# A change to a kernel

A Trainium2 kernel in raw Bass. Each change is traced through the code before it is run; then its result is given, and at the end why.

## The inputs

From the reference program:

~~~python
kernel_name = 'mk_vit_tower_d2_tok_img256_r4_cf2a62'
~~~

The reference program's inputs, by name, type and shape:

~~~text
x: float32 [4, 64, 64, 64]
L0_tok_qkv_w: float32 [192, 64]
L0_tok_qkv_b: float32 [192]
L0_tok_proj_w: float32 [64, 64]
L0_tok_proj_b: float32 [64]
L0_attn_W_qkv: float32 [192, 64]
L0_attn_W_proj: float32 [64, 64]
L0_attn_b_proj: float32 [64]
L0_attn_temperature: float32 [1]
L0_ffn_route_id: int32 [64]
L0_ffn_Wi: float32 [128, 64]
L0_ffn_bi: float32 [128]
L0_ffn_Wr: float32 [2, 16, 128, 128]
L0_ffn_br: float32 [2, 16, 128]
L0_ffn_Ws: float32 [2, 1, 128, 128]
L0_ffn_bs: float32 [2, 1, 128]
L0_ffn_Wo: float32 [64, 128]
L0_ffn_bo: float32 [64]
L1_attn_Wqkv: float32 [64, 192]
L1_attn_bqkv: float32 [192]
L1_ffn_weight: float32 [1, 8, 64, 64]
L1_ffn_proj_w: float32 [8, 64]
L1_ffn_proj_b: float32 [8]
L1_ffn_scale: float32 [1, 1, 64]
~~~

## The kernel

This version passes the check below. Parts that the changes do not touch are left out, as marked.

~~~python
from contextlib import ExitStack
import numpy as np
import concourse.bass as bass
from concourse import mybir
F32 = mybir.dt.float32
BF16 = mybir.dt.bfloat16
I32 = mybir.dt.int32
ALU = mybir.AluOpType
ACT = mybir.ActivationFunctionType
AX = mybir.AxisListType
P = 128
B, H, W, C = 4, 64, 64, 64
NH, HD = 8, 8
TOK = B * H * W
TILES = TOK // P
WIN = 8
QP = 4
NQ = QP * QP
HALF = 3
# ... lines 20 to 26 stand in the diff
TINY = 2.0 ** -126
HID, NEXP, NLAY = 128, 16, 2
NG = 8
EPS = 1e-5
ALPHA = 0.99
STRIPS = H // QP
# ... lines 33 to 38 stand in the diff
    ch = np.arange(C)
    half = HD // 2
    freq = (1.0 / 10000.0 ** (np.arange(0, half, 2, dtype=np.float32) / half)).astype(np.float32)
    _, use, d = head_rows()
    f = freq[(d % half) // 2]
# ... lines 44 to 54 left out
    row = np.arange(P)
    t["q_mask"] = ((row % C // HD)[:, None] == np.arange(NH)[None, :]).astype(np.float32)
    t["ones_h"] = np.broadcast_to(np.arange(4)[:, None] == np.arange(32)[None, :] // HD, (P, 4, 32)).astype(np.float32)
    keys = np.zeros((2, C, 8, KS, KS), np.float32)
    for x in range(2):
        for n in range(8):
            keys[x, HOT[x] + n, n] = 1
# ... lines 62 to 74 stand in the diff
    mask[:, 32 + KS:32 + 2 * KS] = np.where(far, BIG, 0.0)[:, None, None, :]
    for x in range(2):
        mask[x, EDGE[x]] = BIG
    mask = mask.reshape(P, P)
# ... lines 79 to 94 left out
def build(nc, a, out):
    ctx = ExitStack()
    with ctx:
        def sb(name, shape, dt=F32):
            return ctx.enter_context(nc.sbuf_tensor(name, shape, dt))
        def sem(name):
            return ctx.enter_context(nc.semaphore(name))
        bank = {n: ctx.enter_context(nc.psum_tensor("ps_" + n, [P, 512], F32)) for n in ("T", "J1", "AV", "OT")}
# ... lines 103 to 106 left out
        ident = sb("ident", [P, P])
# ... lines 108 to 115 left out
        w_kq2, w_v2, w_p2, bias2 = sb("w_kq2", [P, P]), sb("w_v2", [P, C]), sb("w_p2", [P, 4, C]), sb("bias2", [P, C])
        temp = sb("temp", [P, 1])
# ... lines 118 to 124 left out
        spread_f, spread = sb("spread_f", [P, 4 * P]), sb("spread", [P, 4 * P], BF16)
        lane_sum_f, lane_sum = sb("lane_sum_f", [P, 32]), sb("lane_sum", [P, 2, 32], BF16)
# ... lines 127 to 133 stand in the diff
        prob1, rec1, aT1 = sb("prob1", [P, 4, 512]), sb("rec1", [P, 256]), sb("aT1", [P, 512])
# ... lines 135 to 151 stand in the diff
        hidT = sb("hidT", [P, 3, 256])
        w_exp = sb("w_exp", [P, NLAY, HID + 1])
# ... lines 154 to 156 left out
        gates, xg = sb("gates", [P, 256]), sb("xg", [P, 1024], BF16)
        sgn = prob1[:, :, :].bitcast(BF16)
# ... lines 159 to 168 stand in the diff
        s_w = sem("weights_loaded")
        s_later = sem("later_weights_loaded")
# ... lines 171 to 182 left out
        def times(count, most=None):
            if isinstance(count, int):
                return max(min(count, most) if most else count, 0) + 1
            return count + 1
        s_settled = sem("settled")
        def settle(eng):
            eng.sem_inc(s_settled, 1)
        T1 = named("tok", "x_in", "xT_ps", "xT_sb", "qk_ps", "rope_mul", "rope", "k_ps", "k_sb", "v_ps", "v_sb", "max_ps", "max_done", "top_ps", "top_sb",
                   "scores", "exp_done", "av_done", "rec_done", "attn_out", "proj", "h_done")
        T2 = named("loc", "q_in", "k_in", "edge_in0", "edge_in1", "v_in0", "v_in1", "q_block", "k_patch", "max_ps", "max_done", "maxT", "negmax",
                   "scores", "exp_done", "av_done", "rec_done", "attn_out", "proj", "h_done")
        L = named("pre", "stats", "mv", "veps", "rstd", "xn", "xT_ps", "xT_sb", "kq_ps", "v_ps", "k_sb", "q_sb", "v_sb", "stored0", "stored1",
                  "padded", "biased")
# ... lines 196 to 208 left out
        def rows_of(x):
            return slice(C * x, C * (x + 1))
# ... lines 211 to 226 left out
            return ring(k - 1 if k < 6 else k, par)
        def strips_ahead(eng, front, strip):
# ... lines 229 to 239 stand in the diff
            with eng.Fori(1, NT // 2 - end) as j:
                part(j, 0)
                part(j, 1)
            for j in range(NT // 2 - end, NT // 2):
                part(j, 0)
                part(j, 1)
        def after(j, par):
            return (j, 1) if par == 0 else (j + 1, 0)
        def before(j, par):
            return (j, 0) if par == 1 else (j - 1, 1)
        NT = TOK // 512
        NS = TOK // 256
        block = ctx.enter_context(nc.Block())
        @block.sync
        def _(sp):
# ... lines 255 to 267 left out
            def x_in(i):
                sp.wait_ge(T1["xT_ps"], times(i))
                sp.dma_start(xin[:, :, :], x_v[:, bass.ds(i * 4, 4), :]).then_inc(T1["x_in"], 16)
# ... lines 271 to 273 left out
            for dst, src in loads:
                sp.dma_start(dst, src).then_inc(s_w, 16)
            for n, (dst, src) in enumerate(later):
                sp.dma_start(dst, src).then_inc(s_later, 16)
                if n % 8 == 7 and n < 24:
                    x_in(n // 8 + 1)
            with sp.Fori(4, NT) as i:
# ... lines 281 to 338 stand in the diff
                sp.wait_ge(FF["hid_sb"], times(i * 3))
                settle(sp)
                e = sp.value_load(route_x[0:1, bass.ds(i, 1)], min_val=0, max_val=NEXP)
                sp.dma_start(w_exp[:, :, :], experts[:, :, bass.ds(e, 1), :].rearrange("p l a n -> p l (a n)")).then_inc(FF["w_in"], 16)
            def store(i):
                sp.wait_ge(BN["y"], times(i + 1))
                settle(sp)
                sp.dma_start(o_v[:, bass.ds(i * 2, 2), :], yo[:, :, :]).then_inc(BN["stored"], 16)
# ... lines 347 to 365 left out
        def _(gp):
# ... lines 367 to 372 left out
            for stage in (T2, L):
                for signal in stage.values():
                    gp.sem_inc(signal, 1)
            for n, (dst, value) in enumerate(fills):
                if n:
                    gp.wait_ge(s_const, n)
                gp.memset(dst, value).then_inc(s_const, 1)
            gp.wait_ge(s_const, NCONST)
            gp.wait_ge(s_later, 16 * NLATER)
            gp.tensor_tensor(shared[:, :, 0:HID], shared[:, :, 0:HID],
                             ident[:, :].rearrange("p (a n) -> p a n", a=1).broadcast_to((P, NLAY, P)), ALU.add).then_inc(s_shared, 1)
            gp.wait_ge(s_shared, 1)
            for l in range(NLAY):
                if l:
                    gp.wait_ge(s_prep, l)
# ... lines 388 to 407 stand in the diff
                settle(gp)
                gp.tensor_tensor(q_block[:, par, :].rearrange("c (p h q) -> c p h q", h=NH, q=NQ),
                                 q_st[:, :].rearrange("c (p a q) -> c p a q", a=1, q=NQ).broadcast_to((P, 8, NH, NQ)),
                                 q_mask[:, :].rearrange("c (a h e) -> c a h e", a=1, e=1).broadcast_to((P, 8, NH, NQ)),
# ... lines 412 to 421 stand in the diff
            gp.memset(tile_b[PARTS:P, :, :], 0.0).then_inc(s_clear, 1)
            gp.wait_ge(s_clear, 2)
            def strips(j, par):
# ... lines 425 to 427 left out
                if e is not None:
                    inv_std("ffn", FF, e)
                    gp.wait_ge(FF["xn"], times((e + 1) * 2))
                    settle(gp)
                    gp.tensor_tensor(h[:, bass.ds(e * 2, 2), :], h[:, bass.ds(e * 2, 2), :],
                                     b_o[:, :].rearrange("p (a c) -> p a c", a=1).broadcast_to((P, 2, C)), ALU.add).then_inc(FF["biased"], 1)
# ... lines 434 to 437 left out
        def _(pe):
            def turn(src, width, n, q, k):
                settle(pe)
                for t in range(n):
                    mm = pe.transpose(bank["T"][0:width, t * P:(t + 1) * P], src(t), ident[:, :])
                mm.then_inc(q[k], 1)
            pe.sem_inc(T2["scores"], CREDIT)
            pe.sem_inc(T2["av_done"], CREDIT)
# ... lines 446 to 493 left out
            def tok_scores(i, par):
                pe.wait_ge(T1["top_sb"], times(i + 1))
                settle(pe)
                for g in range(2):
                    for p in range(4):
                        for e in range(2):
                            at = slice((p * 2 + e) * NKT, (p * 2 + e + 1) * NKT)
# ... lines 501 to 511 left out
            def tok_values(i, par):
# ... lines 513 to 520 left out
                for p in range(4):
                    for e in range(2):
                        for j in range(4):
                            at = slice((p * 2 + e) * NKT, (p * 2 + e + 1) * NKT)
# ... lines 525 to 527 left out
            def tok_project(i):
# ... lines 529 to 531 left out
                for y in range(4):
                    for y2 in range(2):
                        for ab in range(2):
                            at = 32 * (2 * y2 + ab)
# ... lines 536 to 538 left out
            def tok(j, par):
                i = j * 2 + par
                last = isinstance(i, int)
# ... lines 542 to 562 left out
            pairs(pe, tok)
# ... lines 564 to 594 stand in the diff
                n = 4 * NKL
                for x in range(2):
                    pe.matmul(m_loc[x][:, 0:n], top_half(q_rows[rows_of(x), :]), top_half(key_rows[rows_of(x), par, g * n:(g + 1) * n]), start=True, stop=False)
                for u in range(4):
                    for x in range(2):
                        at = 4 * g + u
# ... lines 601 to 607 stand in the diff
            def scores(j, par, g):
# ... lines 609 to 613 left out
                for u in range(4):
                    for x in range(2):
                        at = 4 * g + u
                        pe.matmul(s_loc[x][0:NKL, u * P:(u + 1) * P], top_half(key_rows[rows_of(x), par, at * NKL:(at + 1) * NKL]), mT[rows_of(x), par, :],
                                  start=True, stop=False)
                    for x in range(2):
                        at = 4 * g + u
                        mm = pe.matmul(s_loc[x][0:NKL, u * P:(u + 1) * P], key_patch[rows_of(x), par, at * NKL:(at + 1) * NKL],
                                       q_block[rows_of(x), par, at * P:(at + 1) * P], start=False, stop=True)
                mm.then_inc(T2["scores"], 1)
            def values(j, par, g):
                i = j * 2 + par
# ... lines 626 to 631 stand in the diff
                attn = bank["AV"][:, :].rearrange("m (a r p c) -> m p a r c", a=4, r=QP, c=QP)
                for hd in range(4):
                    for x in range(2):
                        for e in range(2):
                            m = slice(32 * (2 * x + e), 32 * (2 * x + e + 1))
                            at = prob1[0:NKL, 2 * g + x, :].rearrange("k (p h r c) -> k h p r c", p=4, h=NH, r=QP)[:, 4 * e + hd, :, :, :]
                            pe.matmul(sums[m, 4 * g:4 * g + 4, :, :], ones_h[0:NKL, hd, :], at, start=hd == 0, stop=hd == 3)
                for u in range(4):
                    for x in range(2):
                        for e in range(2):
                            m = slice(32 * (2 * x + e), 32 * (2 * x + e + 1))
# ... lines 643 to 649 stand in the diff
                for t in range(2):
                    for a4 in range(4):
                        for r in (2 * t, 2 * t + 1):
                            for x in range(2):
                                at = C * (r % 2) + 32 * x
                                mm = pe.matmul(bank["J1"][at:at + 32, t * C:(t + 1) * C], aT1[rows_of(x), a4 * P + 32 * r:a4 * P + 32 * (r + 1)],
# ... lines 656 to 681 stand in the diff
                turns = min(max(j, 0), NSTRIP + 3) if isinstance(j, int) else j
                def weights(k, half, d):
                    settle(pe)
                    for oh in range(2):
                        for a in range(2):
                            at = (2 * (k % 2) + a) * 4 + k // 2
                            mm = pe.matmul(d[:, a * 512 + oh * 256:a * 512 + (oh + 1) * 256], w_parts[:, at, oh, :, :].rearrange("r i o -> r (i o)"),
                                           x_parts[half][:, at * 256:(at + 1) * 256], start=True, stop=True)
                    mm.then_inc(BN["w_ps"], 1)
# ... lines 691 to 840 left out
        def _(act):
# ... lines 842 to 852 left out
            def tok_v(i, par):
                act.wait_ge(T1["v_ps"], times(i + 1))
                act.wait_ge(T1["av_done"], times(i - 1))
                for ab in range(2):
                    for e in range(2):
                        m = slice(C * ab, C * (ab + 1))
                        at = HD * (2 * e + ab)
                        act.activation(v_tok[par][m, :, 4 * e:4 * e + 4, at:at + HD],
                                       bank["T"][m, 0:256].rearrange("k (p h d) -> k p h d", p=4, d=HD)[:, :, 4 * e:4 * e + 4, :], ACT.Copy).then_inc(T1["v_sb"], 1)
            def tok(j, par):
                i = j * 2 + par
                last = isinstance(i, int)
                act.wait_ge(T1["top_ps"], times(i + 1))
                act.activation(top1_T[:, :], s_tok[3][:, 0:P], ACT.Copy, scale=-1.0).then_inc(T1["top_sb"], 1)
                act.wait_ge(T1["av_done"], times(i))
                for n in range(4):
                    act.wait_ge(T1["scores"], times(i * 2 + n // 2 + 1))
# ... lines 870 to 878 left out
            tok_turned(1)
# ... lines 880 to 913 stand in the diff
            def strips(j, par):
# ... lines 915 to 921 left out
                if p is not None:
                    act.wait_ge(BN["y_part"], times(p * 4 + 4))
                    act.wait_ge(BN["y_ps"], times(p))
                    act.activation(ysum[:, :], bank["AV"][:, 0:256], ACT.Copy).then_inc(BN["ysum"], 1)
                if f is not None or g is not None:
                    act.wait_ge(FF["xT_ps"], times(j))
                    act.activation(xfgT[:, :], bank["T"][:, 0:256], ACT.Copy).then_inc(FF["xT_sb"], 1)
# ... lines 929 to 956 left out
        def _(dve):
            def moments(name, q, i, src):
                stats, mv, veps, _ = ln_sb[name]
                n = stats.shape[1]
                for t in range(n):
                    dve.bn_stats(stats[:, t, :], src(t)).then_inc(q["stats"], 1)
                for t in range(n):
                    dve.wait_ge(q["stats"], times(i * n + t + 1))
                    settle(dve)
                    dve.bn_aggr(mv[:, t, :], stats[:, t, :]).then_inc(q["mv"], 1)
                dve.wait_ge(q["mv"], times((i + 1) * n))
                dve.tensor_scalar(veps[:, :], mv[:, :, 1], EPS, None, ALU.add).then_inc(q["veps"], 1)
            def normalize(name, q, i, src, dst, turned, count):
                _, mv, _, rstd = ln_sb[name]
                dve.wait_ge(q["rstd"], times(i + 1))
                dve.wait_ge(turned, times(count))
                for t in range(mv.shape[1]):
                    s = src(t)
                    d = dst(t)
                    if len(d.shape) == 3:
                        s = s.rearrange("p (a c) -> p a c", a=1).broadcast_to((P, 2, C))
                    dve.tensor_scalar(d, s, mv[:, t, 0:1], rstd[:, t:t + 1], ALU.subtract, ALU.mult).then_inc(q["xn"], 1)
            def rows(t0, n):
                return h[:, bass.ds(t0, n), :]
            def row(t0):
                return lambda t: h[:, bass.ds(t0 + t, 1), :].rearrange("p a c -> p (a c)")
# ... lines 983 to 1001 left out
                dve.tensor_tensor(t_cos[:, :], bank["T"][:, :], cos[:, :], ALU.mult).then_inc(T1["rope_mul"], 1)
                dve.tensor_tensor(t_sin[:, :], bank["J1"][:, :], sin[:, :], ALU.mult).then_inc(T1["rope_mul"], 1)
# ... lines 1004 to 1009 left out
                dve.tensor_tensor(rows(i * 4, 4), bank["OT"][:, 0:256].rearrange("p (t c) -> p t c", t=4),
                                  bias1[:, :].rearrange("p (a c) -> p a c", a=1).broadcast_to((P, 4, C)), ALU.add).then_inc(T1["h_done"], 1)
# ... lines 1012 to 1024 left out
            def tok(j, par):
                i = j * 2 + par
                last = isinstance(i, int)
# ... lines 1028 to 1035 left out
            tok_max(0)
            tok_rope(1, 1)
# ... lines 1038 to 1063 stand in the diff
                for x in range(2):
                    dve.tensor_reduce(m_sb[:, C * x + HOT[x] + 4 * g:C * x + HOT[x] + 4 * g + 4], m_loc[x][:, 0:4 * NKL].rearrange("p (u n) -> p u n", u=4),
                                      AX.X, ALU.max).then_inc(T2["max_done"], 1)
            def weigh(i):
                dve.wait_ge(T2["av_done"], credited((i + 1) * 2))
                dve.reciprocal(rec2[:, :], bank["OT"][:, 0:P]).then_inc(T2["rec_done"], 1)
                dve.wait_ge(T2["rec_done"], times(i + 1))
                dve.wait_ge(T2["proj"], times(i))
# ... lines 1072 to 1090 stand in the diff
            dve.wait_ge(T2["h_done"], times(NS))
            def add_rows(i, ps, q):
                dve.tensor_tensor(rows(i * 2, 2), bank[ps][:, 0:128].rearrange("p (t c) -> p t c", t=2), rows(i * 2, 2), ALU.add).then_inc(q["h_done"], 1)
            def gate_weights(j):
                if j == 0:
                    dve.tensor_copy(spread[:, :], spread_f[:, :]).then_inc(s_placed, 1)
                    dve.tensor_copy(lane_sum[:, 0, :], lane_sum_f[:, :]).then_inc(s_placed, 1)
                    dve.tensor_scalar(lane_sum[:, 1, :], lane_sum_f[:, :], 1.0 / TINY, None, ALU.mult).then_inc(s_placed, 1)
# ... lines 1099 to 1102 left out
                    dve.tensor_copy(w_high, w_bin).then_inc(s_placed, 1)
                    dve.wait_ge(s_placed, 4)
                    dve.tensor_tensor(w_rest, w_bin, w_high, ALU.subtract).then_inc(s_placed, 1)
# ... lines 1106 to 1135 left out
                    dve.tensor_scalar(gates[:, :], bank["T"][:, 0:256], b_gate[:, 0:1], 0.0, ALU.add, ALU.is_gt).then_inc(BN["gates"], 1)
                if b is not None:
                    dve.wait_ge(RT["out_ps"], times(b + 1))
                    dve.tensor_tensor(rows(b * 2, 2), bank["OT"][:, 256:384].rearrange("p (t c) -> p t c", t=2), rows(b * 2, 2), ALU.add).then_inc(RT["h_done"], 1)
# ... lines 1140 to 1150 left out
                    dve.tensor_tensor(ud3[:, :], bank["OT"][:, 0:256], decay_q[:, :], ALU.mult).then_inc(RT["ud"], 1)
# ... lines 1152 to 1154 left out
                    dve.tensor_tensor(ys[:, :, :], bank["T"][:, 256:256 + 2 * C].rearrange("p (t c) -> p t c", t=2),
                                      scale_bc[:, :].rearrange("p (a c) -> p a c", a=1).broadcast_to((P, 2, C)), ALU.mult).then_inc(BN["ys"], 1)
# ... lines 1157 to 1171 left out
                    dve.tensor_tensor(sd3[:, :, :], bank["OT"][:, 0:256].rearrange("p (t n) -> p t n", t=2),
                                      decay[:, :].rearrange("p (a n) -> p a n", a=1).broadcast_to((P, 2, P)), ALU.mult).then_inc(RT["sd"], 1)
# ... lines 1174 to 1181 left out
                    dve.tensor_tensor(rows(f * 2, 2), bank["J1"][:, 0:128].rearrange("p (t c) -> p t c", t=2), rows(f * 2, 2), ALU.add).then_inc(FF["h_done"], 1)
# ... lines 1183 to 1189 left out
NSTRIP = TOK // 256
# ... lines 1191 to 1193 left out
def kernel(x, L0_tok_qkv_w, L0_tok_qkv_b, L0_tok_proj_w, L0_tok_proj_b, L0_attn_W_qkv, L0_attn_W_proj, L0_attn_b_proj,
# ... lines 1195 to 1203 left out
    order = C * (use // 2) + (4 * (use % 2) + j) * HD + d
# ... lines 1205 to 1243 left out
~~~

## The check

Each version is built for the chip and then run in the instruction-level simulator with its race detector on. The run must end, and the outputs must be finite and agree with the reference within bounds. A version can fail by a data race, a semaphore race, a deadlock, NaN or inf, wrong values, a read of memory that it has not written, or a refusal by the build. The simulator fills memory that was never written with NaN and refuses most reads of bytes that still belong to an earlier tile.

## Change 1, to the kernel above

~~~diff
--- before.py
+++ after.py
@@ -20,7 +20,10 @@
 KS = QP + 2 * HALF
 NKL = KS * KS
 NKT = WIN * WIN
-PW = W + 2 * HALF
+PR = H + 2 * HALF
+NC = W // QP + 2
+ROW = QP * NC
+LEAD = 5
 EDGE = (C - 1, 0)
 HOT = (0, 1)
 BIG = 1.0e9
@@ -33,6 +36,11 @@
 def head_rows():
     r = np.arange(P)
     return r // 32, r % 32 // HD, r % HD
+def key_order():
+    order = []
+    for b, steps in ((1, (0, 1, 2)), (2, (0, 1, 2)), (0, (1, 2)), (3, (0, 1))):
+        order += [r * KS + QP * step + b - 1 for r in range(KS) for step in steps]
+    return order
 def shape_tables():
     t = {}
     t["ident"] = np.eye(P, dtype=np.float32)
@@ -62,13 +70,14 @@
     for k in range(KS):
         keys[:, 32 + k, :, k, :] = 1
         keys[:, 32 + KS + k, :, :, k] = 1
-    t["key_rows"] = keys.reshape(P, 8 * NKL)
+    order = key_order()
+    t["key_rows"] = keys.reshape(P, 8, NKL)[:, :, order].reshape(P, 8 * NKL)
     edge = np.zeros((STRIPS, 2, 8, KS, KS), np.float32)
     edge[:, 0, 0, :, :HALF] = 1
     edge[:, 1, 7, :, KS - HALF:] = 1
     edge[0, :, :, :HALF, :] = 1
     edge[STRIPS - 1, :, :, KS - HALF:, :] = 1
-    t["edge"] = edge.reshape(STRIPS, 2, 8 * NKL)
+    t["edge"] = edge.reshape(STRIPS, 2, 8, NKL)[:, :, :, order].reshape(STRIPS, 2, 8 * NKL)
     far = np.abs(np.arange(KS)[:, None] - HALF - np.arange(QP)[None, :]) > HALF
     mask = np.zeros((2, C, NH, QP, QP), np.float32)
     mask[:, 32:32 + KS] = np.where(far, BIG, 0.0)[:, None, :, None]
@@ -127,7 +136,7 @@
         half_sum_f, half_sum, scale_bc = sb("half_sum_f", [P, C]), sb("half_sum", [P, C], BF16), sb("scale_bc", [P, C])
         route_i, route_f, route_ok, route_x = sb("route_i", [1, 64], I32), sb("route_f", [1, 64]), sb("route_ok", [1, 64]), sb("route_x", [1, 64], I32)
         minus_half = sb("minus_half", [P, 4])
-        zeros = sb("zeros", [C, HALF * PW])
+        zeros = sb("zeros", [C, 4 * C])
         xin = sb("xin", [P, 4, C])
         xT = sb("xT", [P, 512])
         t_cos, t_sin, rot = sb("t_cos", [P, 512]), sb("t_sin", [P, 512]), sb("rot", [P, 2, 512])
@@ -135,17 +144,17 @@
         top1, top1_T = sb("top1", [P, 4, 32]), sb("top1_T", [P, P], BF16)
         tile_a, tile_b = sb("tile_a", [P, 2, 1024]), sb("tile_b", [P, 2, 1024])
         q_block, v_patch = tile_a, tile_b[0:NKL, :, :].rearrange("k a (p c) -> k a p c", c=C)
-        key_st, key_patch, key_rows = sb("key_st", [P, KS * PW]), sb("key_patch", [P, 2, 8 * NKL]), sb("key_rows", [P, 2, 8 * NKL])
+        key_st, key_patch, key_rows = sb("key_st", [P, KS * ROW]), sb("key_patch", [P, 2, 8 * NKL]), sb("key_rows", [P, 2, 8 * NKL])
         q_st = sb("q_st", [P, P])
         m_sb, mT = sb("m_sb", [P, P]), sb("mT", [P, 2, P], BF16)
         rec2 = sb("rec2", [P, P])
         rstd_warm = sb("table_warm", [P, 1])
-        xn = sb("xn", [P, 4, C])
-        xnp = sb("xnp", [P, 2, 512])
-        kpad, q_sb, v_sb = sb("kpad", [C, 2, WIN * PW]), sb("q_sb", [P, 2, 512]), sb("v_sb", [P, 2, 4, C])
+        xn = sb("xn", [P, 2, C])
+        xnp = sb("xnp", [P, 2, 256])
+        kpad, q_sb, v_sb = sb("kpad", [C, 2, QP * ROW]), sb("q_sb", [P, 2, 256]), sb("v_sb", [P, 2, 2, C])
         xfgT, xrT = sb("xfgT", [P, 256]), sb("xrT", [P, 256])
         ln_sb = {}
-        for n, t in (("pre", 4), ("ffn", 2), ("ret", 2), ("bin", 2)):
+        for n, t in (("pre", 2), ("ffn", 2), ("ret", 2), ("bin", 2)):
             ln_sb[n] = (sb("stats_" + n, [P, t, 6]), sb("mv_" + n, [P, t, 2]), sb("veps_" + n, [P, t]), sb("rstd_" + n, [P, t]))
         xn_fg, xn_r = sb("xn_fg", [P, 2, P]), sb("xn_r", [P, 2, P])
         keep = sb("keep", [P, 2, NSTRIP])
@@ -159,10 +168,10 @@
         x_parts = [tile_a[:, :, :].rearrange("p a n -> p (a n)").bitcast(BF16), tile_b[:, :, :].rearrange("p a n -> p (a n)").bitcast(BF16)]
         PARTS = 96
         w_bin, w_rest = key_patch[0:PARTS, :, :].rearrange("p a n -> p (a n)")[:, 0:1024], key_rows[0:PARTS, :, :].rearrange("p a n -> p (a n)")[:, 0:1024]
-        w_high, w_mid, w_sel = rot[0:PARTS, 0, :].bitcast(BF16), rot[0:PARTS, 1, :].bitcast(BF16), q_sb[0:PARTS, 0, :].bitcast(BF16)
+        w_high, w_mid, w_sel = rot[0:PARTS, 0, :].bitcast(BF16), rot[0:PARTS, 1, :].bitcast(BF16), q_sb[0:PARTS, :, :].rearrange("p a n -> p (a n)").bitcast(BF16)
         ysum, ys, yo = sb("ysum", [P, 256], BF16), sb("ys", [P, 2, C]), sb("yo", [P, 2, C])
-        k_d = nc.dram_tensor("k_d", (B, C, PW * PW), F32, kind="Internal").ap()
-        v_d = nc.dram_tensor("v_d", (B, PW * PW, C), F32, kind="Internal").ap()
+        k_d = nc.dram_tensor("k_d", (B, C, PR * ROW), F32, kind="Internal").ap()
+        v_d = nc.dram_tensor("v_d", (B, PR * ROW, C), F32, kind="Internal").ap()
         q_d = nc.dram_tensor("q_d", (NSTRIP, P, P), F32, kind="Internal").ap()
         x_v = a["x"].rearrange("b (t y) w c -> (y w) (b t) c", y=2)
         o_v = out.rearrange("b (t p) c -> p (b t) c", p=P)
@@ -229,11 +238,20 @@
             front()
             strip(0, 0)
             strip(0, 1)
-            with eng.Fori(1, NSTRIP // 2 - 1) as j:
+            full = (NSTRIP - LEAD - 1) // 2
+            with eng.Fori(1, full) as j:
                 strip(j, 0)
                 strip(j, 1)
-            strip(NSTRIP // 2 - 1, 0)
-            strip(NSTRIP // 2 - 1, 1)
+            for j in range(full, NSTRIP // 2):
+                strip(j, 0)
+                strip(j, 1)
+        def ahead(j, par):
+            i = j * 2 + par
+            m = i + LEAD
+            return m if not isinstance(i, int) or m < NSTRIP else None
+        def made(j, par):
+            i = j * 2 + par
+            return min(i + LEAD + 1, NSTRIP) if isinstance(i, int) else i + LEAD + 1
         def pairs(eng, part, end=1):
             part(0, 0)
             part(0, 1)
@@ -281,58 +299,83 @@
                 x_in(i)
             sp.wait_ge(s_const, NCONST)
             for b in range(B):
-                for at in (0, (PW - HALF) * PW):
-                    sp.dma_start(k_d[b, :, at:at + HALF * PW], zeros[:, :]).then_inc(L["padded"], 16)
-                    sp.dma_start(v_d[b, at:at + HALF * PW, :].rearrange("n c -> (n c)").rearrange("(p n) -> p n", p=C), zeros[:, :]).then_inc(L["padded"], 16)
-                inner = v_d[b, HALF * PW:(PW - HALF) * PW, :].rearrange("(r w) c -> r w c", w=PW)
-                for at in (0, PW - HALF):
-                    sp.dma_start(inner[:, at:at + HALF, :], zeros[:, 0:HALF * C].rearrange("r (w c) -> r w c", c=C)).then_inc(L["padded"], 16)
-            def store_rows(b, w, par):
-                i = b * WIN + w
-                sp.wait_ge(L["k_sb"], times(i + 1))
+                for at in (0, (PR - HALF) * ROW):
+                    sp.dma_start(k_d[b, :, at:at + HALF * ROW], zeros[:, 0:HALF * ROW]).then_inc(L["padded"], 16)
+                    sp.dma_start(v_d[b, at:at + HALF * ROW, :].rearrange("n c -> (n c)").rearrange("(p n) -> p n", p=C), zeros[:, 0:HALF * ROW]).then_inc(L["padded"], 16)
+                inner = v_d[b, HALF * ROW:(PR - HALF) * ROW, :].rearrange("(p g n) c -> p g n c", g=QP, n=NC)
+                for at in (0, NC - 1):
+                    sp.dma_start(inner[:, :, at, :], zeros[:, :].rearrange("p (g c) -> p g c", c=C)).then_inc(L["padded"], 16)
+            def store_rows(b, s, m, par):
+                sp.wait_ge(L["k_sb"], times(m + 1))
                 settle(sp)
-                sp.dma_start(k_d[bass.ds(b, 1), :, bass.ds((w * WIN + HALF) * PW, WIN * PW)].rearrange("a c n -> (a c) n"),
+                sp.dma_start(k_d[bass.ds(b, 1), :, bass.ds((s * QP + HALF) * ROW, QP * ROW)].rearrange("a c n -> (a c) n"),
                              kpad[:, par, :]).then_inc(L["stored%d" % par], 16)
-                sp.wait_ge(L["q_sb"], times((i + 1) * 2))
+                sp.wait_ge(L["q_sb"], times(m + 1))
                 settle(sp)
-                sp.dma_start(q_d[bass.ds(i * 2, 2), :, :].rearrange("t (x c) n -> c (t x) n", c=C),
+                sp.dma_start(q_d[bass.ds(m, 1), :, :].rearrange("t (x c) n -> c (t x) n", c=C),
                              q_sb[C:P, par, :].rearrange("c (a n) -> c a n", n=P)).then_inc(L["stored%d" % par], 16)
-                sp.wait_ge(L["v_sb"], times(i + 1))
+                sp.wait_ge(L["v_sb"], times(m + 1))
                 settle(sp)
-                for y in range(2):
-                    dst = v_d[bass.ds(b, 1), bass.ds((w * WIN + HALF + y) * PW, 7 * PW), :].rearrange("a n c -> (a n) c")
-                    sp.dma_start(bass.AP(dst.tensor, dst.offset + HALF * C, [[C, W], [2 * PW * C, 4], [1, C]]),
-                                 v_sb[C * y:C * (y + 1), par, :, :]).then_inc(L["stored%d" % par], 16)
-            with sp.Fori(0, B) as b:
-                with sp.Fori(0, WIN // 2) as half:
-                    store_rows(b, half * 2, 0)
-                    store_rows(b, half * 2 + 1, 1)
-            for par in range(2):
-                sp.wait_ge(L["stored%d" % par], times(32 * NT))
-            sp.wait_ge(L["padded"], times(16 * 6 * B))
-            sp.wait_ge(T1["av_done"], times(NT))
-            def strip_in(b, s, par):
-                i = b * STRIPS + s
-                sp.wait_ge(T2["k_patch"], times(i))
+                for t in range(2):
+                    dst = v_d[bass.ds(b, 1), bass.ds((s * QP + HALF + 2 * t) * ROW, 2 * ROW), :].rearrange("a n c -> (a n) c")
+                    sp.dma_start(bass.AP(dst.tensor, dst.offset + C, [[NC * C, 2 * QP], [C, W // QP], [1, C]]),
+                                 v_sb[:, par, t, :]).then_inc(L["stored%d" % par], 16)
+            def stored(pair, par):
+                sp.wait_ge(L["stored%d" % par], times((pair + 1) * 64))
+            def keys_in(b, s, i):
+                sp.wait_ge(T2["k_patch"], times(i * 2))
                 settle(sp)
                 for x in range(2):
-                    n = KS * PW - 32 * x
-                    sp.dma_start(key_st[rows_of(x), 0:n], k_d[bass.ds(b, 1), :, bass.ds(s * (QP * PW) + 32 * x, n)].rearrange("a c n -> (a c) n")).then_inc(T2["k_in"], 16)
+                    n = KS * ROW - 8 * x
+                    sp.dma_start(key_st[rows_of(x), 0:n], k_d[bass.ds(b, 1), :, bass.ds(s * (QP * ROW) + 8 * x, n)].rearrange("a c n -> (a c) n")).then_inc(T2["k_in"], 16)
                 sp.wait_ge(T2["q_block"], times(i))
                 settle(sp)
                 sp.dma_start(q_st[:, :], q_d[bass.ds(i, 1), :, :].rearrange("a r n -> (a r) n")).then_inc(T2["q_in"], 16)
+            def edge_in(s, i, par):
                 sp.wait_ge(T2["scores"], credited((i - 1) * 2))
                 settle(sp)
                 sp.dma_start(key_rows[EDGE[0]:C + EDGE[1] + 1, par, :], a["edge"][bass.ds(s, 1), :, :].rearrange("a x n -> (a x) n")).then_inc(T2["edge_in%d" % par], 16)
+            def values_in(b, s, i, par):
                 sp.wait_ge(T2["av_done"], credited((i - 1) * 2))
                 settle(sp)
-                for r in range(KS):
-                    src = v_d[bass.ds(b, 1), bass.ds((s * QP + r) * PW, PW), :].rearrange("a n c -> (a n) c")
-                    sp.dma_start(v_patch[r * KS:(r + 1) * KS, par, :, :], bass.AP(src.tensor, src.offset, [[C, KS], [QP * C, 16], [1, C]])).then_inc(T2["v_in%d" % par], 16)
-            with sp.Fori(0, B) as b:
-                with sp.Fori(0, STRIPS // 2) as pair:
-                    strip_in(b, pair * 2, 0)
-                    strip_in(b, pair * 2 + 1, 1)
+                at = 0
+                for column, first, steps in ((1, 0, 3), (2, 0, 3), (0, 1, 2), (3, 0, 2)):
+                    src = v_d[bass.ds(b, 1), bass.ds(s * (QP * ROW) + column * NC + first, NC), :].rearrange("a n c -> (a n) c")
+                    sp.dma_start(v_patch[at:at + KS * steps, par, :, :].rearrange("k a c -> k (a c)"),
+                                 bass.AP(src.tensor, src.offset, [[ROW * C, KS], [C, steps], [1, (W // QP) * C]])).then_inc(T2["v_in%d" % par], 16)
+                    at += KS * steps
+            def strip_io(b, s, pair, par):
+                i = b * STRIPS + s
+                whole = isinstance(s, int)
+                last = whole and isinstance(b, int) and b == B - 1
+                edge_in(s, i, par)
+                if not last or s + 1 < STRIPS:
+                    over = whole and s + 1 == STRIPS
+                    if not last or s + 2 < STRIPS:
+                        stored(b * (STRIPS // 2) + pair + 1, par)
+                    keys_in(b + 1 if over else b, 0 if over else s + 1, i + 1)
+                values_in(b, s, i, par)
+                if not last or s + 3 < STRIPS:
+                    over = whole and s + 3 >= STRIPS
+                    store_rows(b + 1 if over else b, s + 3 - STRIPS if over else s + 3, i + 3, 1 - par)
+            def image(b):
+                with sp.Fori(0, STRIPS // 2 - 2) as pair:
+                    strip_io(b, pair * 2, pair, 0)
+                    strip_io(b, pair * 2 + 1, pair, 1)
+                for pair in (STRIPS // 2 - 2, STRIPS // 2 - 1):
+                    strip_io(b, pair * 2, pair, 0)
+                    strip_io(b, pair * 2 + 1, pair, 1)
+            sp.wait_ge(T1["av_done"], times(NT))
+            store_rows(0, 0, 0, 0)
+            store_rows(0, 1, 1, 1)
+            sp.wait_ge(L["padded"], times(16 * 6 * B))
+            stored(0, 0)
+            stored(0, 1)
+            keys_in(0, 0, 0)
+            store_rows(0, 2, 2, 0)
+            with sp.Fori(0, B - 1) as b:
+                image(b)
+            image(B - 1)
             sp.wait_ge(s_prep, 2)
             sp.wait_ge(s_route, 3)
             def weights_in(i):
@@ -388,20 +431,21 @@
                 gp.tensor_tensor(experts[:, l, :, :], experts[:, l, :, :],
                                  shared[:, l, :].rearrange("p (a n) -> p a n", a=1).broadcast_to((P, NEXP + 1, HID + 1)), ALU.add).then_inc(s_prep, 1)
             gp.wait_ge(s_prep, NLAY)
-            def patches(buf):
+            def patches(buf, at, columns, steps):
                 v = buf[:, :]
-                return bass.AP(v.tensor, v.offset, [list(v.ap[0]), [QP, 8], [PW, KS], [1, KS]])
+                return bass.AP(v.tensor, v.offset + at, [list(v.ap[0]), [1, 8], [columns, 2], [ROW, KS], [1, steps]])
             def inv_std(name, q, i):
                 _, _, veps, rstd = ln_sb[name]
                 gp.wait_ge(q["veps"], times(i + 1))
                 gp.tensor_tensor(rstd[:, :], veps[:, :], minus_half[:, 0:veps.shape[1]], ALU.pow).then_inc(q["rstd"], 1)
-            with gp.Fori(0, NT) as i:
-                inv_std("pre", L, i)
-                gp.wait_ge(L["xn"], times((i + 1) * 4))
+            def norm_and_bias(m):
+                inv_std("pre", L, m)
+                bias_rows(m)
+            def bias_rows(m):
+                gp.wait_ge(L["xn"], times((m + 1) * 2))
                 settle(gp)
-                gp.tensor_tensor(h[:, bass.ds(i * 4, 4), :], h[:, bass.ds(i * 4, 4), :],
-                                 bias2[:, :].rearrange("p (a c) -> p a c", a=1).broadcast_to((P, 4, C)), ALU.add).then_inc(L["biased"], 1)
-            gp.wait_ge(T1["scores"], times(NT * 2))
+                gp.tensor_tensor(h[:, bass.ds(m * 2, 2), :], h[:, bass.ds(m * 2, 2), :],
+                                 bias2[:, :].rearrange("p (a c) -> p a c", a=1).broadcast_to((P, 2, C)), ALU.add).then_inc(L["biased"], 1)
             def strip_patches(i, par):
                 gp.wait_ge(T2["q_in"], times((i + 1) * 16))
                 gp.wait_ge(T2["scores"], credited((i - 1) * 2))
@@ -412,10 +456,26 @@
                                  ALU.mult).then_inc(T2["q_block"], 1)
                 gp.wait_ge(T2["k_in"], times((i + 1) * 32))
                 settle(gp)
-                gp.tensor_copy(key_patch[:, par, :].rearrange("c (p r w) -> c p r w", p=8, r=KS), patches(key_st)).then_inc(T2["k_patch"], 1)
-            with gp.Fori(0, NS, 2) as i:
-                strip_patches(i, 0)
-                strip_patches(i + 1, 1)
+                keys = key_patch[:, par, :].rearrange("c (p n) -> c p n", p=8)
+                gp.tensor_copy(keys[:, :, 0:6 * KS].rearrange("c p (b r w) -> c p b r w", b=2, r=KS), patches(key_st, NC, NC, 3)).then_inc(T2["k_patch"], 1)
+                gp.tensor_copy(keys[:, :, 6 * KS:10 * KS].rearrange("c p (b r w) -> c p b r w", b=2, r=KS), patches(key_st, 1, 3 * NC - 1, 2)).then_inc(T2["k_patch"], 1)
+            def front():
+                for m in range(LEAD + 1):
+                    norm_and_bias(m)
+                gp.wait_ge(T1["scores"], times(NT * 2))
+                strip_patches(0, 0)
+                strip_patches(1, 1)
+            def strip(j, par):
+                i = j * 2 + par
+                m = made(j, par)
+                nxt = not isinstance(i, int) or i + 2 < NS
+                if not isinstance(m, int) or m < NS:
+                    inv_std("pre", L, m)
+                if nxt:
+                    strip_patches(i + 2, par)
+                if not isinstance(m, int) or m < NS:
+                    bias_rows(m)
+            strips_ahead(gp, front, strip)
             gp.wait_ge(T2["h_done"], times(NS))
             gp.memset(tile_a[PARTS:P, :, :], 0.0).then_inc(s_clear, 1)
             gp.wait_ge(s_clear, 1)
@@ -564,31 +624,31 @@
             tok_project(NT - 1)
             pe.wait_ge(s_later, 16 * NLATER)
             pe.wait_ge(s_const, NCONST)
-            def pre_turn(i):
-                pe.wait_ge(L["xn"], times((i + 1) * 4))
-                pe.wait_ge(L["xT_sb"], times(i))
-                turn(lambda t: xn[:, t, :], C, 4, L, "xT_ps")
-            def pre(j, par):
-                i = j * 2 + par
-                if not isinstance(i, int) or i + 1 < NT:
-                    pre_turn(i + 1)
-                pe.wait_ge(L["xT_sb"], times(i + 1))
-                pe.wait_ge(L["k_sb"], times(i))
-                pe.wait_ge(L["q_sb"], times(i * 2))
-                settle(pe)
-                pe.matmul(bank["J1"][:, :], w_kq2[:, :], xnp[:, par, :], start=True, stop=True).then_inc(L["kq_ps"], 1)
-                pe.wait_ge(L["v_sb"], times(i))
-                settle(pe)
-                for t in range(4):
-                    mm = pe.matmul(bank["J2"][:, t * C:(t + 1) * C], xnp[:, par, t * P:(t + 1) * P], w_v2[:, :], start=True, stop=True)
+            def pre_turn(m):
+                pe.wait_ge(L["xn"], times((m + 1) * 2))
+                pe.wait_ge(L["xT_sb"], times(m))
+                settle(pe)
+                for t in range(2):
+                    mm = pe.transpose(bank["T"][0:C, 256 + t * P:256 + (t + 1) * P], xn[:, t, :], ident[:, :])
+                mm.then_inc(L["xT_ps"], 1)
+            def pre_values(m, par):
+                pe.wait_ge(L["xT_sb"], times(m + 1))
+                pe.wait_ge(L["v_sb"], times(m))
+                settle(pe)
+                for t in range(2):
+                    mm = pe.matmul(bank["OT"][:, 256 + t * C:256 + (t + 1) * C], xnp[:, par, t * P:(t + 1) * P], w_v2[:, :], start=True, stop=True)
                 mm.then_inc(L["v_ps"], 1)
-            pre_turn(0)
-            pairs(pe, pre)
+            def pre_keys(m, par, added):
+                pe.wait_ge(L["k_sb"], times(m))
+                pe.wait_ge(L["q_sb"], times(m))
+                pe.wait_ge(T2["h_done"], times(added))
+                settle(pe)
+                pe.matmul(bank["J1"][:, 256:512], w_kq2[:, :], xnp[:, par, :], start=True, stop=True).then_inc(L["kq_ps"], 1)
             def peak(j, par, g):
                 i = j * 2 + par
                 if g == 0:
                     pe.wait_ge(T2["q_block"], times(i + 1))
-                    pe.wait_ge(T2["k_patch"], times(i + 1))
+                    pe.wait_ge(T2["k_patch"], times((i + 1) * 2))
                     pe.wait_ge(T2["edge_in%d" % par], times((j + 1) * 16))
                 pe.wait_ge(T2["max_done"], times(i * 4 + 2 * g))
                 settle(pe)
@@ -601,7 +661,8 @@
                         mm = pe.matmul(m_loc[x][:, u * NKL:(u + 1) * NKL], top_half(q_block[rows_of(x), par, at * P:(at + 1) * P]),
                                        top_half(key_patch[rows_of(x), par, at * NKL:(at + 1) * NKL]), start=False, stop=u == 3)
                 mm.then_inc(T2["max_ps"], 1)
-            def turn_maxima(i):
+            def turn_maxima(i, turned):
+                pe.wait_ge(L["xT_sb"], times(turned))
                 pe.wait_ge(T2["max_done"], times((i + 1) * 4))
                 pe.wait_ge(T2["negmax"], times(i))
                 pe.transpose(bank["T"][:, 0:P], m_sb[:, :], ident[:, :]).then_inc(T2["maxT"], 1)
@@ -626,6 +687,7 @@
                 if g == 0:
                     pe.wait_ge(T2["v_in%d" % par], times((j + 1) * 16 * KS))
                     pe.wait_ge(T2["attn_out"], times(i))
+                    pe.wait_ge(L["v_sb"], times(made(j, par)))
                 pe.wait_ge(T2["exp_done"], times(i * 4 + 2 * g + 2))
                 settle(pe)
                 sums = bank["OT"][:, 0:P].rearrange("m (r p c) -> m p r c", r=QP, c=QP)
@@ -643,7 +705,9 @@
                             at = prob1[0:NKL, 2 * g + x, u * P + C * e:u * P + C * (e + 1)].rearrange("k (a r c) -> k a r c", a=4, r=QP)
                             mm = pe.matmul(attn[m, 4 * g + u, :, :, :], v_patch[:, par, 8 * x + 4 * g + u, 32 * e:32 * (e + 1)], at, start=True, stop=True)
                 mm.then_inc(T2["av_done"], 1)
-            def project(i):
+            def project(i, taken):
+                pe.wait_ge(L["k_sb"], times(taken))
+                pe.wait_ge(L["q_sb"], times(taken))
                 pe.wait_ge(T2["attn_out"], times(i + 1))
                 pe.wait_ge(T2["h_done"], times(i))
                 settle(pe)
@@ -656,26 +720,37 @@
                                                w_p2[rows_of(x), a4, :], start=a4 == 0, stop=a4 == 3)
                 mm.then_inc(T2["proj"], 1)
             def front():
+                for m in range(LEAD):
+                    pre_turn(m)
+                    pre_values(m, m % 2)
+                    pre_keys(m, m % 2, 0)
                 peak(0, 0, 0)
                 peak(0, 0, 1)
-                turn_maxima(0)
+                turn_maxima(0, LEAD)
             def strip(j, par):
                 i = j * 2 + par
+                m = ahead(j, par)
                 first, last = isinstance(i, int) and i == 0, isinstance(i, int) and i == NS - 1
                 scores(j, par, 0)
+                if not last:
+                    peak(*after(j, par), 0)
+                if m is not None:
+                    pre_turn(m)
                 if not first:
-                    project(i - 1)
+                    project(i - 1, min(i + LEAD, NS) if isinstance(i, int) else i + LEAD)
+                if m is not None:
+                    pre_values(m, 1 - par)
                 scores(j, par, 1)
                 if not last:
-                    peak(*after(j, par), 0)
+                    peak(*after(j, par), 1)
                 values(j, par, 0)
+                if m is not None:
+                    pre_keys(m, 1 - par, i)
                 if not last:
-                    peak(*after(j, par), 1)
+                    turn_maxima(i + 1, made(j, par))
                 values(j, par, 1)
-                if not last:
-                    turn_maxima(i + 1)
             strips_ahead(pe, front, strip)
-            project(NS - 1)
+            project(NS - 1, NS)
             pe.matmul(bank["AV"][:, C:C + P], w_qT[:, :], w_kT[:, :], start=True, stop=True).then_inc(s_qk, 1)
             def strips(j, par):
                 f, r, g, n, q, p = (inside(j - k) for k in (1, 2, 4, 5, 6, 7))
@@ -880,34 +955,44 @@
             pairs(act, tok)
             act.wait_ge(s_later, 16 * NLATER)
             act.wait_ge(s_const, NCONST)
-            def pre_turned(i, par):
-                act.wait_ge(L["xT_ps"], times(i + 1))
-                act.wait_ge(L["v_ps"], times(i - 1))
-                act.activation(xnp[0:C, par, :], bank["T"][0:C, :], ACT.Copy).then_inc(L["xT_sb"], 1)
-            def pre(j, par):
-                i = j * 2 + par
-                if not isinstance(i, int) or i + 1 < NT:
-                    pre_turned(i + 1, 1 - par)
-                act.wait_ge(L["kq_ps"], times(i + 1))
-                act.wait_ge(L["stored%d" % par], times(j * 64))
-                act.activation(kpad[:, par, :].rearrange("c (r w) -> c r w", w=PW)[:, :, HALF:HALF + W],
-                               bank["J1"][0:C, :].rearrange("c (r w) -> c r w", w=W), ACT.Copy).then_inc(L["k_sb"], 1)
-                act.wait_ge(L["v_ps"], times(i + 1))
-                act.activation(v_sb[:, par, :, :], bank["J2"][:, 0:256].rearrange("p (t c) -> p t c", t=4), ACT.Copy).then_inc(L["v_sb"], 1)
-            pre_turned(0, 0)
-            pairs(act, pre)
+            def pre_turned(m, par):
+                act.wait_ge(L["xT_ps"], times(m + 1))
+                act.wait_ge(L["kq_ps"], times(m - 1))
+                act.activation(xnp[0:C, par, :].rearrange("c (r b q) -> c r b q", r=QP, b=QP),
+                               bank["T"][0:C, 256:512].rearrange("c (r q b) -> c r b q", r=QP, b=QP), ACT.Copy).then_inc(L["xT_sb"], 1)
+            def pre_values(m, pair, par):
+                act.wait_ge(L["v_ps"], times(m + 1))
+                act.wait_ge(L["stored%d" % par], times(pair * 64))
+                act.activation(v_sb[:, par, :, :], bank["OT"][:, 256:384].rearrange("p (t c) -> p t c", t=2), ACT.Copy).then_inc(L["v_sb"], 1)
+            def pre_keys(m, pair, par):
+                act.wait_ge(L["kq_ps"], times(m + 1))
+                act.wait_ge(L["stored%d" % par], times(pair * 64))
+                act.activation(kpad[:, par, :].rearrange("c (g q) -> c g q", q=NC)[:, :, 1:1 + W // QP],
+                               bank["J1"][0:C, 256:512].rearrange("c (g q) -> c g q", q=W // QP), ACT.Copy).then_inc(L["k_sb"], 1)
             def neg_max(i, par):
                 act.wait_ge(T2["maxT"], times(i + 1))
                 act.activation(mT[:, par, :], bank["T"][:, 0:P], ACT.Copy, scale=-1.0).then_inc(T2["negmax"], 1)
             def front():
+                for m in range(LEAD):
+                    pre_turned(m, m % 2)
+                    pre_values(m, m // 2, m % 2)
+                    pre_keys(m, m // 2, m % 2)
                 neg_max(0, 0)
             def strip(j, par):
                 i = j * 2 + par
-                for g in range(2):
+                m = ahead(j, par)
+                def weights(g):
                     act.wait_ge(T2["scores"], credited(i * 2 + g + 1))
                     act.wait_ge(T2["av_done"], credited((i - 1) * 2 + g + 1))
                     for x in range(2):
                         act.activation(prob1[0:NKL, 2 * g + x, :], s_loc[x][0:NKL, :], ACT.Exp).then_inc(T2["exp_done"], 1)
+                weights(0)
+                if m is not None:
+                    pre_turned(m, 1 - par)
+                    pre_values(m, j + 2 + par, 1 - par)
+                weights(1)
+                if m is not None:
+                    pre_keys(m, j + 2 + par, 1 - par)
                 if not isinstance(i, int) or i + 1 < NS:
                     neg_max(i + 1, 1 - par)
             strips_ahead(act, front, strip)
@@ -1038,26 +1123,16 @@
             pairs(dve, tok)
             tok_rows(NT - 1)
             routes()
-            def pre_norm(i):
-                normalize("pre", L, i, row(i * 4), lambda t: xn[:, t, :], L["xT_ps"], i)
-            def pre(j, par):
-                i = j * 2 + par
-                last = isinstance(i, int)
-                if not last or i + 1 < NT:
-                    pre_norm(i + 1)
-                if not last or i + 2 < NT:
-                    moments("pre", L, i + 2, row((i + 2) * 4))
-                dve.wait_ge(L["kq_ps"], times(i + 1))
-                dve.wait_ge(L["stored%d" % par], times(j * 64))
-                for t in range(2):
-                    dve.tensor_scalar(q_sb[C:P, par, t * 256:(t + 1) * 256].rearrange("c (p r w) -> c p r w", p=16, r=QP),
-                                      bank["J1"][C:P, t * 256:(t + 1) * 256].rearrange("c (r p w) -> c p r w", p=16, r=QP),
-                                      temp[C:P, :], float(HD ** -0.5), ALU.mult, ALU.mult).then_inc(L["q_sb"], 1)
-            moments("pre", L, 0, row(0))
-            pre_norm(0)
-            moments("pre", L, 1, row(4))
-            pairs(dve, pre)
-            dve.wait_ge(L["biased"], times(NT))
+            def pre_norm(m):
+                normalize("pre", L, m, row(m * 2), lambda t: xn[:, t, :], L["xT_ps"], m)
+            def pre_moments(m):
+                moments("pre", L, m, row(m * 2))
+            def pre_queries(m, pair, par):
+                dve.wait_ge(L["kq_ps"], times(m + 1))
+                dve.wait_ge(L["stored%d" % par], times(pair * 64))
+                dve.tensor_scalar(q_sb[C:P, par, :].rearrange("c (p r w) -> c p r w", p=16, r=QP),
+                                  bank["J1"][C:P, 256:512].rearrange("c (r w p) -> c p r w", p=16, r=QP),
+                                  temp[C:P, :], float(HD ** -0.5), ALU.mult, ALU.mult).then_inc(L["q_sb"], 1)
             def maxima(i, g):
                 dve.wait_ge(T2["max_ps"], times(i * 2 + g + 1))
                 dve.wait_ge(T2["maxT"], times(i))
@@ -1072,19 +1147,38 @@
                 dve.tensor_tensor(aT1[:, :].rearrange("m (a n) -> m a n", a=4), bank["AV"][:, :].rearrange("m (a n) -> m a n", a=4),
                                   rec2[:, :].rearrange("m (a n) -> m a n", a=1).broadcast_to((P, 4, P)), ALU.mult).then_inc(T2["attn_out"], 1)
             def residual(i):
+                dve.wait_ge(L["biased"], times(i + 1))
                 dve.wait_ge(T2["proj"], times(i + 1))
                 dve.tensor_tensor(rows(i * 2, 2), bank["J1"][:, 0:128].rearrange("p (t c) -> p t c", t=2), rows(i * 2, 2), ALU.add).then_inc(T2["h_done"], 1)
             def front():
+                pre_moments(0)
+                pre_norm(0)
+                pre_moments(1)
+                for m in range(LEAD):
+                    pre_norm(m + 1)
+                    if m + 2 <= LEAD:
+                        pre_moments(m + 2)
+                    pre_queries(m, m // 2, m % 2)
                 maxima(0, 0)
                 maxima(0, 1)
             def strip(j, par):
                 i = j * 2 + par
+                m = ahead(j, par)
+                nxt = made(j, par)
+                more = not isinstance(nxt, int) or nxt < NS
                 first, last = isinstance(i, int) and i == 0, isinstance(i, int) and i == NS - 1
+                if not last:
+                    maxima(i + 1, 0)
                 if not first:
                     residual(i - 1)
+                if more:
+                    pre_moments(nxt)
                 if not last:
-                    maxima(i + 1, 0)
                     maxima(i + 1, 1)
+                if m is not None:
+                    pre_queries(m, j + 2 + par, 1 - par)
+                if more:
+                    pre_norm(nxt)
                 weigh(i)
             strips_ahead(dve, front, strip)
             residual(NS - 1)
~~~

### Trace

1. Hunks in order.
- Constants: `PW` (70) is replaced by `PR`=70, `NC`=18, `ROW`=72, `LEAD`=5.
- `key_order`, `key_rows`, `edge`: the 100 keys are permuted.
- Shapes: `zeros` [64,256], `key_st` 720 columns, `xn`, `xnp`, `kpad`, `q_sb`, `v_sb` sized for 256 tokens, `ln_sb["pre"]` 2.
- `w_sel` view of `q_sb`; `k_d`, `v_d` get `PR*ROW` entries.
- `strips_ahead`: `full`=29; new `ahead`, `made`.
- SP: padding DMAs, `store_rows`, `stored`, `keys_in`, `edge_in`, `values_in`, `strip_io`, `image`; semaphores `stored0/1`, `k_in`, `v_in0/1`.
- GpSimd: `patches` with five dims, two copies on `k_patch`, `pre` work inside the strips.
- PE: `pre_turn` (T 256:512), `pre_values` (OT 256:384), `pre_keys` (J1 256:512); a changed count in `peak`, new waits in `turn_maxima`, `values`, `project`.
- ACT: `pre_turned`, `pre_values`, `pre_keys`.
- DVE: `pre_norm`, `pre_moments`, `pre_queries`, `residual` waits on `biased`.

2. Layout. A padded row is 4 columns b of 18 entries. Window column w = 4*step+b-1 has pixel 4p+w-3 = 4(p+step-1)+b, entry p+step. `key_order` gives 30+30+20+20 keys. `patches(key_st, NC, NC, 3)` reads b=1,2; `patches(key_st, 1, 3*NC-1, 2)` reads b=0 from step 1, then offset 54, b=3 step 0. The orders agree. The largest index is 54+7+648+1=710, below the 712 columns loaded for x=1.

3. The `v_in` count. The new `values_in` runs
`for column, first, steps in ((1, 0, 3), (2, 0, 3), (0, 1, 2), (3, 0, 2)):`
with one `dma_start(...).then_inc(T2["v_in%d" % par], 16)` per trip: 4 DMAs, 64 per strip. The removed loop was `for r in range(KS):`, 10 DMAs, 160 per strip. The consumer line in PE `values` stands in the diff as unchanged context:
`pe.wait_ge(T2["v_in%d" % par], times((j + 1) * 16 * KS))`.
`KS` = 4+2*3 = 10. `times` adds 1 for GpSimd's opening `gp.sem_inc(signal, 1)` over T2. So strip 0 needs `v_in0` ≥ 161, while `values_in` of strip 0 raises it to 1+64 = 65. The old constant matches the old loop, and not the new one.

4. Can later strips fill the count? `v_in0` is raised by strips 0, 2, 4: 65, 129, 193. Strip 4 is therefore needed. `values_in` opens with `sp.wait_ge(T2["av_done"], credited((i - 1) * 2))`. `credited` and `CREDIT` are defined in lines left out. Their meaning follows from printed uses: PE starts with `pe.sem_inc(T2["av_done"], CREDIT)`, `values` adds 1 per g, and `weigh(i)` waits `credited((i + 1) * 2)` for both halves of strip i. So `credited(n)` means n increments. Strip 2 waits `credited(2)`: both `values` of strip 0.

5. The cycle. PE `strip(0, 0)` reaches `values(0, 0, 0)` and waits for `v_in0` ≥ 161. SP, in program order, passes strip 0 (count −2) and strip 1 (count 0, raising only `v_in1`). At strip 2 it stops at the latest in `values_in` on `av_done`. After the opening increments, only `mm.then_inc(T2["av_done"], 1)` in `values` raises that semaphore, behind PE's wait. `v_in0` stays at 65 on every schedule. Each side waits on the other for ever. No value between 65 and 161 is reached, so no early release or ambiguous wait arises there.

6. Does something fail before that point? The code up to it is the fronts and the first part of strip 0. PSUM banks first. T: `pre_turn(m)` waits `xT_sb` m, so ACT has read turn m−1. `turn_maxima(0, LEAD)` waits `xT_sb` 5. `pre_turn(5)` writes T while `neg_max(0)` reads T 0:128: it follows `scores(0,0,0)`, which reads `mT` written by `neg_max`; that wait is in lines 609 to 613, left out, and is required by the data flow.

7. J1 and OT against the end of the token stage. `pre_values(0)` writes OT after `xT_sb` 1, which follows `xn`, written by DVE after `tok_rows(NT - 1)`, whose add reads OT. DVE's `moments` read of `h` after that add is as in the removed sequence `moments("pre", L, 0, row(0))` but on rows 0,1, written 31 trips earlier; ordered through `rstd` and earlier waits left out. In J1, ACT reads partitions 0:64 and DVE 64:128. The Trainium skill, PSUM — Partial Sum Buffer, states that different quadrants of one bank may be used at once. `pre_keys(m)` waits `k_sb` m and `q_sb` m before overwriting.

8. Front deadlock? ACT `pre_values(2, 1, 0)` waits `stored0` ≥ 65: `store_rows(0,0,0,0)` issues k, q and two v DMAs, 64 in all, after `k_sb`, `q_sb`, `v_sb` 1. m=3 needs `stored1` 65, from `store_rows(0,1,1,1)`. m=4 needs `stored0` 129, from `store_rows(0,2,2,0)`, behind `keys_in(0,0,0)`, which waits `k_patch` ≥ 1 and `q_block` ≥ 1, both met by the opening increments. DVE: `pre_norm(m+1)` waits `xT_ps` m+1; PE `pre_keys(m)` waits `q_sb` m, from DVE's previous trip. GpSimd's six `norm_and_bias` need `veps` and `xn` up to m=5, supplied by `pre_moments(5)` and `pre_norm(5)`. `strip_patches(1, 1)` needs `keys_in(0,1,1)` from `strip_io` 0, behind `stored(1, 0)` = 129. The fronts end.

9. DRAM reads. Strip s reads padded rows 4s..4s+9, image rows up to 4s+6, groups s−1..s+1. `keys_in(0,0,0)` follows `padded` (24 DMAs, 384), `stored(0,0)` and `stored(0,1)`. `keys_in` for strip 1 follows group 2. `values_in` of strip 0 reads entries first+step..+15, at most 17, all written by padding or stores. Stores in flight write other rows. On `stored0`, group 2's DMAs are issued only after SP saw 65, so that count is unambiguous; group 4 is issued in strip 1, after `stored(1,0)`.

10. `kpad` pads. ACT writes entries 1..16 of each 18; entries 0 and 17 come from the `fills`, which are left out. `zeros` and `kpad` changed width, and whether the fill covers the whole tensors cannot be seen. A partial fill would surface as an unwritten read in the first store.

11. `h` rows. `bias_rows(m)` waits `xn` (m+1)*2, after DVE's reads of those rows. DVE's `pre_moments(m+2)` reads other rows. `residual(i)` waits `biased` i+1.

12. Operands. The GpSimd copies have a partition dim plus four free dims; the Trainium skill, SBUF — State Buffer, names a 4-D tensor layout for an operand, which holds four. `values_in` has a source [10, steps, 1024] against a destination [10*steps, 1024], and the v store has source [128,64] against destination [8,16,64]. Element counts agree; the Trainium skill does not say that the dims must match, so a refusal remains possible only. SBUF use falls for `xn`, `xnp`, `kpad`, `q_sb`, `v_sb`. `w_sel` still spans 512 fp32.

13. Weighing. The `v_in` mismatch of steps 3 to 5 is certain on every schedule and is met at strip 0's first `values`. A build refusal of the new access patterns, or an unwritten `kpad` pad, would come earlier but is only possible. The forecast is a deadlock: PE waiting for `v_in0` ≥ 161 while SP waits on `av_done`.

Verdict before the run: it deadlocks (chance of passing: 2 in 100).

### Result

The version deadlocked.

~~~text
DeadlockException: Deadlock detected!
simulate(): machine quiescent with 5 timeline(s) still parked — deadlock:
  Core 0: PE waits for SP, SP waits for PE.
  The program has branches, so an instruction said to be still to come may never run.
  Core 0: PE is stuck at I-3981 (EventSemaphore, just before kernel.py:700): loc_v_in0 (Sem138) is 65 and must be >= 161. SP I-295 (DMACopy, kernel.py:344) adds 16 on each pass of its loop, and SP is stuck in that loop at I-284; 23 more instructions would add to it.
  Core 0: SP is stuck at I-284 (EventSemaphore, just before kernel.py:344): loc_av_done (Sem148) is 5 and must be >= 7. PE I-4014 (Matmult, kernel.py:706) would add 1, but comes 33 instructions after I-3981, where PE is stuck; 19 more instructions would add to it.
  Core 0: DVE is stuck at I-9101 (EventSemaphore, just before kernel.py:1133): pre_kq_ps (Sem160) is 6 and must be >= 7. PE I-4019 (Matmult, kernel.py:646) would add 1, but comes 36 instructions after I-3981, where PE is stuck; 4 more instructions would add to it.
  Core 0: PL is stuck at I-1822 (EventSemaphore, just before kernel.py:447): pre_xn (Sem157) is 13 and must be >= 15. DVE I-9105 (TensorScalarPtr, kernel.py:1063) would add 1, but comes 3 instructions after I-9101, where DVE is stuck; 7 more instructions would add to it.
  Core 0: ACT is stuck at I-8015 (EventSemaphore, just before kernel.py:970): pre_kq_ps (Sem160) is 6 and must be >= 7. PE I-4019 (Matmult, kernel.py:646) would add 1, but comes 36 instructions after I-3981, where PE is stuck; 4 more instructions would add to it.
~~~

## Trying a fix

Steps 3 to 5 found this fault. PE stands at `loc_v_in0` 65, required 161; SP stands at `loc_av_done` 5, required 7. `16 * KS` still counts ten DMAs where `values_in` issues four, so the PE wait must count 64 per strip.

~~~diff
--- before.py
+++ after.py
@@ -686,5 +686,5 @@
                 i = j * 2 + par
                 if g == 0:
-                    pe.wait_ge(T2["v_in%d" % par], times((j + 1) * 16 * KS))
+                    pe.wait_ge(T2["v_in%d" % par], times((j + 1) * 16 * 4))
                     pe.wait_ge(T2["attn_out"], times(i))
                     pe.wait_ge(L["v_sb"], times(made(j, par)))
~~~

Strip 0 now waits for 65, exactly what its four DMAs and the opening increment give. The next loads into that buffer follow `av_done` of the strip that reads it, so they cannot fill the count early. The printed waits on `k_patch` and `stored0/1` agree with their new producers. What remains is a fault that the deadlock hid: a race in the interleaved strips, a key order that gives wrong values, or a wait in a left-out line. A pass is the likelier end. Chance of passing: 80 in 100.

The patched version passed the check.

The pass confirms that `16 * 4` matches the four DMAs of `values_in` and that no hidden fault shows in the simulator; the patched version was not run on a chip. The patch cures the fault: PE waits for all four loads and for nothing else. It gives up no overlap and no part of the change, and no other printed wait on `v_in` needs mending. The new key layout is not proven apart from the whole.

## Why change 1 failed

The deciding rule comes from the code: a wait must not ask for more than the increments that can arrive without the waiter's own later work, and a wait for all the loads of a trip must count what those loads add, here 16 per DMA, together with the increments of earlier trips and any opening increment. Before the change the loop over `KS` rows and the factor `KS` in the PE wait agreed, which protected these lines. The arithmetic holds on every schedule, so a chip would hang too (not run).

The trace in hindsight. Step 3 decided it; steps 4 and 5 closed the cycle as reported.

Step 6, "The code up to it is the fronts and the first part of strip 0", holds for PE; SP ran on to strip 2's `values_in`, as step 5 says. Step 7 is right on the rows: the removed call began at `row(0)` and covered rows 0 to 3, the new one covers rows 0 and 1, written 31 trips before `tok_rows(NT - 1)`. Its "ordered through `rstd`" is wrong for that read: `inv_std` raises `rstd` only after `veps`, which follows the `moments` read, so the order rests on the left-out waits alone.

Steps 4, 6, 7 and 10 rested on left-out lines; the message confirms step 4's reading of `credited`. The build accepted the operands of step 12. The patched version, differing in one line, settles the `kpad` pads and bank order for the simulator only.

To carry over. When a change alters how many DMAs fill a buffer per trip, find every wait on that semaphore, unchanged context lines included, and recompute its count from the increments of all the DMAs that it must cover, 16 for each DMA here, together with those of earlier trips and any opening increment.
